# Expert phase: PSUM bank of the gate-row broadcast, and the order of PE work around it

A Trainium2 kernel in raw Bass, reviewed for correctness before it was run.

## The reference

~~~python
import numpy as np
import jax
import jax.numpy as jnp
def _softmax(x, axis=-1):
    return jax.nn.softmax(x, axis=axis)
def _gelu(x):
    return jax.nn.gelu(x, approximate=True)
def _silu(x):
    return jax.nn.silu(x)
def _sigmoid(x):
    return jax.nn.sigmoid(x)
def _layernorm(x, axis=-1, eps=1e-5):
    m = jnp.mean(x, axis=axis, keepdims=True)
    v = jnp.var(x, axis=axis, keepdims=True)
    return (x - m) / jnp.sqrt(v + eps)
def _scatter_add(tgt, idx, src, axis=0):
    return tgt.at[idx].add(src)
def _segment_sum(src, seg, n):
    return jax.ops.segment_sum(src, seg, n)
kernel_name = 'mk_conv_attn_hybrid_d2_conv_nchw384_68fdc5'
def setup_inputs(seed: int = 0):
    np.random.seed(seed)
    _w = jnp.asarray
    def _rec_inputs():
        import jax
        import jax.numpy as jnp
        _gk = jax.random.key(seed)
        x = -0.001003 + 1 * jax.random.normal(jax.random.fold_in(_gk, 1), (4, 384, 32, 32), jnp.float32)
        return x
    x = _rec_inputs()
    def _L0_conv_setup():
        import jax, jax.numpy as jnp
        import numpy as np
        D_MODEL = 192
        D_STATE = 16
        SSM_RATIO = 2.0
        D_INNER = int(SSM_RATIO * D_MODEL)
        DT_RANK = int(np.ceil(D_MODEL / 16))
        K_GROUP = 4
        BATCH, HH, WW = (4, 32, 32)
        DT_MIN, DT_MAX = (0.001, 0.1)
        LN_EPS = 1e-05
        def _cross_scan(x):
            B, D, H, W = x.shape
            x0 = x.reshape(B, D, H * W)
            x1 = jnp.transpose(x, (0, 1, 3, 2)).reshape(B, D, H * W)
            return jnp.stack([x0, x1, x0[..., ::-1], x1[..., ::-1]], axis=1)
        def _cross_merge(ys, H, W):
            B, K, D, L = ys.shape
            y0 = ys[:, 0]
            y2 = ys[:, 2][..., ::-1]
            yt = ys[:, 1] + ys[:, 3][..., ::-1]
            yt = jnp.transpose(yt.reshape(B, D, W, H), (0, 1, 3, 2)).reshape(B, D, L)
            return y0 + y2 + yt
        def _selective_scan(u, dt, A, Bs, Cs):
            dt_l = jnp.moveaxis(dt, -1, 0)
            u_l = jnp.moveaxis(u, -1, 0)
            B_l = jnp.moveaxis(Bs, -1, 0)
            C_l = jnpp_move = jnp.moveaxis(Cs, -1, 0)
            def step(h, inp):
                dtt, ut, bt, ct = inp
                dA = jnp.exp(dtt[..., None] * A)
                h = h * dA + (dtt * ut)[..., None] * bt[:, :, None, :]
                y = jnp.einsum('bkdn,bkn->bkd', h, ct)
                return (h, y)
            h0 = jnp.zeros(u.shape[:3] + (A.shape[-1],), dtype=u.dtype)
            _, ys = jax.lax.scan(step, h0, (dt_l, u_l, B_l, C_l))
            return jnp.moveaxis(ys, 0, -1)
        key = jax.random.key(seed)
        ks = jax.random.split(key, 6)
        x = jax.random.normal(ks[0], (BATCH, D_INNER, HH, WW), dtype=jnp.float32)
        x_proj_weight = jax.random.normal(ks[1], (K_GROUP, DT_RANK + 2 * D_STATE, D_INNER), dtype=jnp.float32) * D_INNER ** (-0.5)
        dt_projs_weight = jax.random.normal(ks[2], (K_GROUP, D_INNER, DT_RANK), dtype=jnp.float32) * DT_RANK ** (-0.5)
        dt = jnp.exp(jax.random.uniform(ks[3], (K_GROUP, D_INNER)) * (np.log(DT_MAX) - np.log(DT_MIN)) + np.log(DT_MIN))
        dt = jnp.clip(dt, 0.0001, None)
        dt_projs_bias = dt + jnp.log(-jnp.expm1(-dt))
        A = jnp.tile(jnp.arange(1, D_STATE + 1, dtype=jnp.float32)[None, :], (K_GROUP * D_INNER, 1))
        A_logs = jnp.log(A)
        Ds = jnp.ones((K_GROUP * D_INNER,), dtype=jnp.float32)
        ln_weight = jnp.ones((D_INNER,), dtype=jnp.float32)
        ln_bias = jnp.zeros((D_INNER,), dtype=jnp.float32)
        return {'x': x, 'x_proj_weight': x_proj_weight, 'dt_projs_weight': dt_projs_weight, 'dt_projs_bias': dt_projs_bias, 'A_logs': A_logs, 'Ds': Ds, 'ln_weight': ln_weight, 'ln_bias': ln_bias}
    _L0_conv_all = _L0_conv_setup()
    _L0_conv_in = {k: v for k, v in _L0_conv_all.items() if k in ('x_proj_weight', 'dt_projs_weight', 'dt_projs_bias', 'A_logs', 'Ds', 'ln_weight', 'ln_bias', )}
    del _L0_conv_all
    def _L1_attn_setup():
        import jax, jax.numpy as jnp
        import numpy as np
        N_EMBD = 384
        BLOCK_SIZE = 256
        HEAD_SIZE = 384
        B, T = (512, 256)
        key = jax.random.key(seed)
        k1, k2, k3, k4 = jax.random.split(key, 4)
        scale = 1.0 / np.sqrt(N_EMBD)
        return {'x': jax.random.normal(k1, (B, T, N_EMBD), dtype=jnp.float32), 'Wq': jax.random.normal(k2, (N_EMBD, HEAD_SIZE), dtype=jnp.float32) * scale, 'Wk': jax.random.normal(k3, (N_EMBD, HEAD_SIZE), dtype=jnp.float32) * scale, 'Wv': jax.random.normal(k4, (N_EMBD, HEAD_SIZE), dtype=jnp.float32) * scale}
    _L1_attn_all = _L1_attn_setup()
    _L1_attn_in = {k: v for k, v in _L1_attn_all.items() if k in ('Wq', 'Wk', 'Wv', )}
    del _L1_attn_all
    def _L1_ffn_setup():
        import jax, jax.numpy as jnp
        import numpy as np
        NUM_EXPERTS = 4
        TOP_K = 2
        DIM = 384
        HID = 4 * DIM
        key = jax.random.key(seed)
        ks = jax.random.split(key, 5)
        B, S = (16, 2048)
        scale_in = 1.0 / np.sqrt(DIM)
        scale_hid = 1.0 / np.sqrt(HID)
        return {'x': jax.random.normal(ks[0], (B, S, DIM), dtype=jnp.float32), 'gate_w': jax.random.normal(ks[1], (DIM, NUM_EXPERTS), dtype=jnp.float32) * scale_in, 'gate_b': jnp.zeros((NUM_EXPERTS,), dtype=jnp.float32), 'w1': jax.random.normal(ks[2], (NUM_EXPERTS, DIM, HID), dtype=jnp.float32) * scale_in, 'b1': jnp.zeros((NUM_EXPERTS, HID), dtype=jnp.float32), 'w2': jax.random.normal(ks[3], (NUM_EXPERTS, HID, DIM), dtype=jnp.float32) * scale_hid, 'b2': jnp.zeros((NUM_EXPERTS, DIM), dtype=jnp.float32)}
    _L1_ffn_all = _L1_ffn_setup()
    _L1_ffn_in = {k: v for k, v in _L1_ffn_all.items() if k in ('gate_w', 'gate_b', 'w1', 'b1', 'w2', 'b2', )}
    del _L1_ffn_all
    return {
        "x": x,
        "L0_conv_x_proj_weight": _L0_conv_in["x_proj_weight"],
        "L0_conv_dt_projs_weight": _L0_conv_in["dt_projs_weight"],
        "L0_conv_dt_projs_bias": _L0_conv_in["dt_projs_bias"],
        "L0_conv_A_logs": _L0_conv_in["A_logs"],
        "L0_conv_Ds": _L0_conv_in["Ds"],
        "L0_conv_ln_weight": _L0_conv_in["ln_weight"],
        "L0_conv_ln_bias": _L0_conv_in["ln_bias"],
        "L1_attn_Wq": _L1_attn_in["Wq"],
        "L1_attn_Wk": _L1_attn_in["Wk"],
        "L1_attn_Wv": _L1_attn_in["Wv"],
        "L1_ffn_gate_w": _L1_ffn_in["gate_w"],
        "L1_ffn_gate_b": _L1_ffn_in["gate_b"],
        "L1_ffn_w1": _L1_ffn_in["w1"],
        "L1_ffn_b1": _L1_ffn_in["b1"],
        "L1_ffn_w2": _L1_ffn_in["w2"],
        "L1_ffn_b2": _L1_ffn_in["b2"],
    }
def reference(x, L0_conv_x_proj_weight, L0_conv_dt_projs_weight, L0_conv_dt_projs_bias, L0_conv_A_logs, L0_conv_Ds, L0_conv_ln_weight, L0_conv_ln_bias, L1_attn_Wq, L1_attn_Wk, L1_attn_Wv, L1_ffn_gate_w, L1_ffn_gate_b, L1_ffn_w1, L1_ffn_b1, L1_ffn_w2, L1_ffn_b2):
    import jax
    import jax.numpy as jnp
    def _L0_conv_ref(x, x_proj_weight, dt_projs_weight, dt_projs_bias, A_logs, Ds, ln_weight, ln_bias):
        import jax, jax.numpy as jnp
        import numpy as np
        D_MODEL = 192
        D_STATE = 16
        SSM_RATIO = 2.0
        D_INNER = int(SSM_RATIO * D_MODEL)
        DT_RANK = int(np.ceil(D_MODEL / 16))
        K_GROUP = 4
        BATCH, HH, WW = (4, 32, 32)
        DT_MIN, DT_MAX = (0.001, 0.1)
        LN_EPS = 1e-05
        def _cross_scan(x):
            B, D, H, W = x.shape
            x0 = x.reshape(B, D, H * W)
            x1 = jnp.transpose(x, (0, 1, 3, 2)).reshape(B, D, H * W)
            return jnp.stack([x0, x1, x0[..., ::-1], x1[..., ::-1]], axis=1)
        def _cross_merge(ys, H, W):
            B, K, D, L = ys.shape
            y0 = ys[:, 0]
            y2 = ys[:, 2][..., ::-1]
            yt = ys[:, 1] + ys[:, 3][..., ::-1]
            yt = jnp.transpose(yt.reshape(B, D, W, H), (0, 1, 3, 2)).reshape(B, D, L)
            return y0 + y2 + yt
        def _selective_scan(u, dt, A, Bs, Cs):
            dt_l = jnp.moveaxis(dt, -1, 0)
            u_l = jnp.moveaxis(u, -1, 0)
            B_l = jnp.moveaxis(Bs, -1, 0)
            C_l = jnpp_move = jnp.moveaxis(Cs, -1, 0)
            def step(h, inp):
                dtt, ut, bt, ct = inp
                dA = jnp.exp(dtt[..., None] * A)
                h = h * dA + (dtt * ut)[..., None] * bt[:, :, None, :]
                y = jnp.einsum('bkdn,bkn->bkd', h, ct)
                return (h, y)
            h0 = jnp.zeros(u.shape[:3] + (A.shape[-1],), dtype=u.dtype)
            _, ys = jax.lax.scan(step, h0, (dt_l, u_l, B_l, C_l))
            return jnp.moveaxis(ys, 0, -1)
        B, D, H, W = x.shape
        K = x_proj_weight.shape[0]
        N = D_STATE
        R = dt_projs_weight.shape[-1]
        L = H * W
        xs = _cross_scan(x)
        x_dbl = jnp.einsum('bkdl,kcd->bkcl', xs, x_proj_weight)
        dts, Bs, Cs = (x_dbl[:, :, :R], x_dbl[:, :, R:R + N], x_dbl[:, :, R + N:])
        dts = jnp.einsum('bkrl,kdr->bkdl', dts, dt_projs_weight)
        A = -jnp.exp(A_logs.astype(jnp.float32)).reshape(K, D, N)
        dt = jax.nn.softplus(dts.astype(jnp.float32) + dt_projs_bias.astype(jnp.float32)[None, :, :, None])
        u = xs.astype(jnp.float32)
        Bs = Bs.astype(jnp.float32)
        Cs = Cs.astype(jnp.float32)
        ys = _selective_scan(u, dt, A, Bs, Cs)
        ys = ys + Ds.astype(jnp.float32).reshape(K, D)[None, :, :, None] * u
        y = _cross_merge(ys, H, W).reshape(B, D, H, W)
        yc = jnp.transpose(y, (0, 2, 3, 1))
        mu = jnp.mean(yc, axis=-1, keepdims=True)
        var = jnp.mean((yc - mu) ** 2, axis=-1, keepdims=True)
        yc = (yc - mu) * jax.lax.rsqrt(var + LN_EPS) * ln_weight + ln_bias
        y = jnp.transpose(yc, (0, 3, 1, 2)).astype(x.dtype)
        return jax.nn.gelu(y, approximate=False)
    def _L1_attn_ref(x, Wq, Wk, Wv):
        import jax, jax.numpy as jnp
        import numpy as np
        N_EMBD = 384
        BLOCK_SIZE = 256
        HEAD_SIZE = 384
        B, T = (512, 256)
        q = jnp.einsum('btc,ch->bth', x, Wq)
        k = jnp.einsum('btc,ch->bth', x, Wk)
        v = jnp.einsum('btc,ch->bth', x, Wv)
        scale = k.shape[-1] ** (-0.5)
        scores = jnp.einsum('bth,bsh->bts', q, k) * scale
        t = q.shape[1]
        causal = jnp.tril(jnp.ones((t, t), dtype=bool))
        scores = jnp.where(causal, scores, -jnp.inf)
        attn = jax.nn.softmax(scores, axis=-1)
        out = jnp.einsum('bts,bsh->bth', attn, v)
        return out
    def _L1_ffn_ref(x, gate_w, gate_b, w1, b1, w2, b2):
        import jax, jax.numpy as jnp
        import numpy as np
        NUM_EXPERTS = 4
        TOP_K = 2
        DIM = 384
        HID = 4 * DIM
        scores = jnp.einsum('bsd,de->bse', x, gate_w) + gate_b
        probs = jax.nn.softmax(scores, axis=-1)
        topk_vals, topk_idx = jax.lax.top_k(probs, TOP_K)
        mask = jnp.sum(jax.nn.one_hot(topk_idx, NUM_EXPERTS, dtype=probs.dtype), axis=-2)
        masked = probs * mask
        masked = masked / (jnp.sum(masked, axis=-1, keepdims=True) + 1e-09)
        h = jax.nn.gelu(jnp.einsum('bsd,edh->ebsh', x, w1) + b1[:, None, None, :], approximate=False)
        y = jnp.einsum('ebsh,ehd->ebsd', h, w2) + b2[:, None, None, :]
        out = jnp.einsum('bse,ebsd->bsd', masked, y)
        return out
    def _gn(v, G=32, eps=1e-5):
        B_, C_, H_, W_ = v.shape
        g = v.reshape(B_, G, C_ // G, H_, W_)
        m = jnp.mean(g, axis=(2, 3, 4), keepdims=True)
        s = jnp.var(g, axis=(2, 3, 4), keepdims=True)
        return ((g - m) / jnp.sqrt(s + eps)).reshape(v.shape)
    def _ln_c(v, eps=1e-6):
        m = jnp.mean(v, axis=1, keepdims=True)
        s = jnp.var(v, axis=1, keepdims=True)
        return (v - m) / jnp.sqrt(s + eps)
    def _ln_t(v, eps=1e-5):
        m = jnp.mean(v, axis=-1, keepdims=True)
        s = jnp.var(v, axis=-1, keepdims=True)
        return (v - m) / jnp.sqrt(s + eps)
    def _to_tokens(v):
        B_, C_, H_, W_ = v.shape
        return v.reshape(B_, C_, H_ * W_).transpose(0, 2, 1)
    def _from_tokens(t, like):
        B_, C_, H_, W_ = like.shape
        return t.transpose(0, 2, 1).reshape(B_, C_, H_, W_)
    x = x + _L0_conv_ref(_gn(x), L0_conv_x_proj_weight, L0_conv_dt_projs_weight, L0_conv_dt_projs_bias, L0_conv_A_logs, L0_conv_Ds, L0_conv_ln_weight, L0_conv_ln_bias)
    t = _to_tokens(x)
    t = t + _L1_attn_ref(_ln_t(t), L1_attn_Wq, L1_attn_Wk, L1_attn_Wv)
    t = t + _L1_ffn_ref(_ln_t(t), L1_ffn_gate_w, L1_ffn_gate_b, L1_ffn_w1, L1_ffn_b1, L1_ffn_w2, L1_ffn_b2)
    x = _from_tokens(t, x)
    return x
_drawn_inputs = setup_inputs
def setup_inputs(seed=0):
    import zlib
    import numpy as np
    out = dict(_drawn_inputs(seed))
    spreads = {'L0_conv_Ds': (1.0, 0.2),
     'L0_conv_ln_weight': (1.0, 0.2),
     'L0_conv_ln_bias': (0.0, 0.1),
     'L1_ffn_gate_b': (0.0, 0.1),
     'L1_ffn_b1': (0.0, 0.1),
     'L1_ffn_b2': (0.0, 0.1)}
    factors = {}
    for name, (base, spread) in spreads.items():
        noise = np.random.default_rng([zlib.crc32(name.encode()), seed]).standard_normal(out[name].shape)
        drawn = base * np.exp(spread * noise) if base else spread * noise
        out[name] = jnp.asarray(drawn.astype(out[name].dtype))
    for name, factor in factors.items():
        out[name] = (out[name] * factor).astype(out[name].dtype)
    return out
~~~

## The kernel before

This version passed the check below.

Parts that the change does not touch are left out, as marked.

~~~python
from contextlib import ExitStack
import concourse.bass as bass
from concourse import mybir
F32 = mybir.dt.float32
BF16 = mybir.dt.bfloat16
ALU = mybir.AluOpType
ACT = mybir.ActivationFunctionType
AX = mybir.AxisListType
P = 128
NB, C, HH, WW = 4, 384, 32, 32
L = HH * WW
CT = C // P
HALF = 512
NH = L // HALF
K, N, R = 4, 16, 12
BC = 2 * N
TT = L // P
NE, HID = 4, 4 * C
PAIRS = HID // (2 * P)
GROUP = C // 32
EPS = 1e-5
MASKED = -1e30
RING = 3
SCALE = float(C) ** -0.5
DTB, ALOG, DSK, LNW, LNB, CHAN = 0, K, K + K * N, 2 * K + K * N, 2 * K + K * N + 1, 2 * K + K * N + 2
def build(nc, x, xpw, dtw, chan, wqkv, gate_w, gate_b, b1, b2, wpk, gmat, lower, out):
    with ExitStack() as ctx:
        def sb(name, shape, dt=F32):
            return ctx.enter_context(nc.sbuf_tensor(name, shape, dt))
        def sem(name):
            return ctx.enter_context(nc.semaphore(name))
# ... lines 32 to 46 left out
        ytmp = sb("ytmp", [P, CT, HALF])
        gbc = sb("gbc", [P, HALF])
        small = sb("small", [P, L + C + NE * P + P])
        gt = small[0:NE, 0:L]
        b2_sb = small[0:NE, L:L + C]
        sel4 = small[0:NE, L + C:L + C + NE * P].rearrange("p (e n) -> p e n", e=NE)
        selc = small[0:NE, L + C + NE * P:]
        dtw_sb = small[3 * BC:3 * BC + R, 0:K * C].rearrange("p (k c) -> p k c", k=K)
        ident = sb("ident", [P, P])
# ... lines 56 to 77 left out
        ps = ctx.enter_context(nc.psum_tensor("ps", [P, 8 * HALF], F32))
        def banks(a, n=1):
            return ps[:, a * HALF:(a + n) * HALF]
        PB, PM, PH, PY = 0, 2, 3, 5
        PO = 7
        BLOCKS = [(j, o) for j in range(CT) for o in range(CT) if abs(j - o) <= 1]
# ... lines 84 to 165 left out
        sel_copy = sem("expert_row_selected")
        gbc_full = sem("gate_row_full")
        gbc_copy = sem("gate_row_copied")
        y_read = sem("expert_out_read")
        x1_ffn = sem("x1_from_experts")
        out_done = sem("out_stored")
        CONST_LOADS = 6
        GN_STEPS, SPLIT_STEPS, GATE_STEPS = 12, 6, 14
        MISC_K = NH + 2 * N
        SUM_PE = 2
        AHEAD = N - 6
        GN_K = 1
        T_NORM, T_KV, T_TILE, T_GATE = 3, 4, 7, 16
        SIDE = T_GATE + 4
        KV = TT + CT * NH
        E_B = NE * NH
        PAIRS_B = E_B * PAIRS
# ... lines 183 to 190 left out
        def is_int(i, value):
            return isinstance(i, int) and i == value
        def first_of_all(b, k):
            return is_int(b, 0) and k == 0
        def following(b, k):
            if k + 1 < K:
# ... lines 197 to 323 left out
        def _(act):
# ... lines 325 to 341 left out
            def group_mean(b):
                act.wait_ge(misc_full, sums_use(b, 0) + 1)
                act.activation(gmean[:], banks(PM)[:, 0:CT], ACT.Copy).then_inc(misc_free, 1)
            def group_rstd(b):
                act.wait_ge(misc_full, sums_use(b, 1) + 1)
# ... lines 347 to 349 left out
            def copy_rows(b, k, s):
# ... lines 351 to 353 left out
                act.activation(xd[0:3 * BC + R, s * HALF:(s + 1) * HALF], banks(PM)[0:3 * BC + R, :],
                               ACT.Copy).then_inc(misc_free, 1)
            def step_tile(b, k, j):
                kk = b * K + k
# ... lines 358 to 364 left out
                act.wait_ge(dt_read, kk * CT + (j + 1))
                act.activation(tmp[:, j, :], dt[:, j, :], ACT.Abs).then_inc(dt_abs, 1)
                act.wait_ge(dt_abs, kk * CT + (j + 1))
                act.activation(tmp[:, j, :], tmp[:, j, :], ACT.Exp, scale=-1.0).then_inc(sp_exp, 1)
            def steps(b, k):
                kk = b * K + k
                step_exp(b, k, 0)
                for j in range(1, CT):
                    step_tile(b, k, j)
                    step_exp(b, k, j)
                c_row(b, k, 0, 0)
                act.wait_ge(dbu_done, kk * (N * CT) + 1)
                for j in range(CT):
                    act.wait_ge(sp_exp, kk * CT + (j + 1))
                    act.activation(dtu[:, j, :], tmp[:, j, :], ACT.Ln, bias=one_c[:, 0:1]).then_inc(sp_ln, 1)
                act.wait_ge(sp_corr, kk * CT + CT)
            def decay(b, k, n, j):
                if isinstance(n, int) and n == 0:
                    if j == 1:
                        act.wait_ge(dt_pool, (b * K + k) + 1)
                    else:
                        act.wait_ge(dt_dve, (b * K + k) * 2 + (j // 2 + 1))
                act.wait_ge(scan_done, ((b * K + k) * N + n) * CT + (j + 1))
                act.wait_ge(c_dve, 2)
                act.activation(by_rows(da[:, j, :], k), rows(dt[:, j, :]), ACT.Exp,
                               scale=nega[:, j, bass.ds(n + k * N, 1)]).then_inc(da_done, 1)
            def c_half(b, k, n, par, s):
                if s == 0 and not (first_of_all(b, k) and isinstance(n, int) and n == 0):
                    act.wait_ge(hc_done, ((b * K + k) * N + n - 1) * CT + 1)
                act.wait_ge(misc_full, c_use(b, k, n) + (s + 1))
                act.activation(by_rows(cbc[:, par, :], k)[:, s * (HH // NH):(s + 1) * (HH // NH), :],
                               rows(banks(PM)), ACT.Copy).then_inc(misc_free, 1)
            def decays(b, k, n):
                after = following(b, k) if isinstance(n, int) else None
                for j in range(CT):
                    decay(b, k, n, j)
                    if after and n == N - 1 and j == 0:
                        step_tile(*after, 0)
                if after and n == N - 1:
                    steps(*after)
                if after and n - (AHEAD + 1) in range(NH):
                    copy_rows(*after, n - (AHEAD + 1))
                if k == GN_K and not is_int(b, NB - 1):
                    if is_int(n, AHEAD + 3):
                        group_mean(b + 1)
                    if is_int(n, AHEAD + 4):
                        group_rstd(b + 1)
            def state(b, k, n, par):
                decays(b, k, n)
                if not is_int(n, N - 1):
                    c_row(b, k, n + 1, 1 - par)
            def c_row(b, k, n, par):
                for s in range(NH):
                    c_half(b, k, n, par, s)
            def scan_gelu(b):
                for j in range(CT):
                    act.wait_ge(ln_out, b * (3 * NH) + NH)
                    act.activation(x1[:, j, :], x1[:, j, :], ACT.Gelu, scale=ch[:, j, LNW:LNW + 1],
                                   bias=ch[:, j, LNB:LNB + 1]).then_inc(ssm_act, 1)
            def kv_copies(b, i0, i1):
                for i in range(i0, i1):
                    act.wait_ge(kv_full, b * KV + (i + 1))
                    src = banks(PH + i % 2)
                    if i < TT:
                        act.activation(vv[:, i, :], src[:, 0:C], ACT.Copy).then_inc(kv_copy, 1)
                    else:
                        o, s = (i - TT) // NH, (i - TT) % NH
                        act.activation(kt[:, o, s * HALF:(s + 1) * HALF], src, ACT.Copy).then_inc(kv_copy, 1)
            def q_tile(b, i):
                act.wait_ge(q_full, b * TT + (i + 1))
                act.activation(qt[:], banks(PO)[:, 0:C].rearrange("p (t n) -> p t n", t=CT), ACT.Copy).then_inc(q_copy, 1)
            def probs(b, i):
                w = (i + 1) * P
                act.wait_ge(sm_step, b * (3 * TT) + 3 * (i + 1))
                if i >= 2:
                    act.wait_ge(pt_full, b * TT + (i - 1))
                act.activation(prob[i % 2][:, 0:w], banks(PY, 2)[:, 0:w], ACT.Exp, scale=SCALE,
                               bias=nbias[:, i % 2:i % 2 + 1], accum_out=rsum[:, i % 2:i % 2 + 1]).then_inc(p_exp, 1)
            def turned(b, i):
                w = (i + 1) * P
                act.wait_ge(pt_full, b * TT + (i + 1))
                if i >= 1:
                    act.wait_ge(o_full, b * TT + i)
                act.activation(pt[:, 0:w], banks(PH, 2)[:, 0:w], ACT.Copy).then_inc(pt_copy, 1)
            def gate_exp(b):
                act.wait_ge(g_step, b * GATE_STEPS + 3)
                act.activation(gp, gs, ACT.Exp).then_inc(g_exp, 1)
            def gate_rows(b):
                act.wait_ge(g_turn, b + 1)
                act.activation(gt, banks(PY, 2)[0:NE, :], ACT.Copy).then_inc(g_copy, 1)
            def gate_row(b, q):
                if q % PAIRS != 1:
                    return
                ec = q // PAIRS
                act.wait_ge(gbc_full, b * E_B + (ec + 1))
                act.activation(gbc[:], banks(PY), ACT.Copy).then_inc(gbc_copy, 1)
            def activate(b, q):
                e, chunk, p = q // (NH * PAIRS), q // PAIRS % NH, q % PAIRS
                if p == 0 and chunk == 0:
                    act.activation(selc, sel4[:, e, :], ACT.Copy).then_inc(sel_copy, 1)
                act.wait_ge(pair_used, b * PAIRS_B + (q + RING - 1))
                for s in range(2):
                    col = 2 * (e * PAIRS + p) + s
                    act.wait_ge(l1_full, b * (2 * PAIRS_B) + (2 * q + s + 1))
                    act.activation(hid[:, p % 2, s, :], banks(PH + s), ACT.Gelu,
                                   bias=b1_sb[:, col:col + 1]).then_inc(gelu_done, 1)
            def side(b, m):
                if m == 0:
                    norm_squares(b * 3, x1, tmp)
                if m == 1:
                    norm_rstd(b * 3, scan_rstd)
                if m == 2:
                    scan_gelu(b)
                if m == T_NORM:
                    norm_squares(b * 3 + 1, xln, tmp)
                    norm_rstd(b * 3 + 1, rstd)
                if T_KV <= m <= T_TILE:
                    first, last = kv_part(m)
                    kv_copies(b, max(first - 2, 0), min(last - 2, KV))
                i = m - T_TILE
                if i == 0:
                    q_tile(b, 0)
                if 1 <= i + 1 < TT:
                    q_tile(b, i + 1)
                if 1 <= i <= TT:
                    turned(b, i - 1)
                if 0 <= i < TT:
                    probs(b, i)
                if m == T_GATE:
                    norm_squares(b * 3 + 2, xln, spare)
                    norm_rstd(b * 3 + 2, rstd)
                if m == T_GATE + 1:
                    gate_exp(b)
                if m == T_GATE + 2:
                    gate_rows(b)
            def beside(b):
                for k in range(K):
                    for n in range(N):
                        m = k * N + n
                        if m < SIDE:
                            state(b, k, n, n % 2)
                            side(b - 1, m)
                            continue
                        decays(b, k, n)
                        for i, q in enumerate(pairs_at(m)):
                            activate(b - 1, q)
                            if i == 0 and n < N - 1:
                                c_row(b, k, n + 1, 1 - n % 2)
                            gate_row(b - 1, q)
            group_mean(0)
            group_rstd(0)
            copy_rows(0, 0, 0)
            copy_rows(0, 0, 1)
            step_tile(0, 0, 0)
            steps(0, 0)
            for k in range(K):
                state(0, k, 0, 0)
                state(0, k, 1, 1)
                with act.Fori(2, AHEAD, 2) as n:
                    state(0, k, n, 0)
                    state(0, k, n + 1, 1)
                for n in range(AHEAD, N):
                    state(0, k, n, n % 2)
            with act.Fori(1, NB - 1) as b:
                beside(b)
            beside(NB - 1)
            for m in range(SIDE):
                side(NB - 1, m)
            for q in range(PAIRS_B):
                activate(NB - 1, q)
                gate_row(NB - 1, q)
        @block.vector
        def _(dve):
            for s in (x1_ssm, split_step, dtu_dve, misc_free, hc_done, gelu_done, dbu_done, y_read, x1_ffn, out_done):
                dve.sem_inc(s, 1)
            dve.sem_inc(scan_done, CT)
            dve.sem_inc(acc_done, CT)
            dve.sem_inc(acc_pe, SUM_PE)
            dve.sem_inc(pair_used, RING)
            dve.wait_ge(c_exp, 1)
            dve.tensor_scalar(nega, nega, -1.0, None, ALU.mult).then_inc(c_dve, 1)
            dve.tensor_reduce(dsum[:], ch[:, :, DSK:DSK + K], AX.X, ALU.add).then_inc(c_dve, 1)
            dve.wait_ge(c_dve, 2)
            def norm_centre(c, src, dst, bank):
                for s in range(NH):
                    dve.wait_ge(ln_mean, c * NH + (s + 1))
                    dve.tensor_tensor(half(dst, s), half(src, s), tiles(banks(bank + s)), ALU.subtract
                                      ).then_inc(ln_cent, 1)
            def norm_scale(c, dst, r):
                for s in range(NH):
                    dve.wait_ge(ln_rstd, c * NH + (s + 1))
# ... lines 556 to 634 left out
            def scans(b, k, n, lag=False):
                g = (b * K + k) * N + n
                for j in range(CT):
                    if j == SUM_PE and lag:
                        last_sum(k, n - 1)
                    dve.wait_ge(da_done, g * CT + (j + 1))
                    dve.wait_ge(dbu_done, g * CT + (j + 2))
                    if is_int(b, 0) and j < SUM_PE:
                        dve.wait_ge(acc_pe, g * SUM_PE + (j + 1))
                    else:
# ... lines 645 to 654 left out
            def sums(b, k, n):
# ... lines 656 to 663 left out
                for j in range(CT):
                    if k == 0 and is_int(n, 0):
                        dve.wait_ge(acc_init, b * CT + (j + 1))
                    dve.wait_ge(hc_done, g * CT + (j + 2))
                    dve.tensor_tensor(rows(acc[:, j, :]), rows(acc[:, j, :]), by_rows(h[:, j, :], k),
                                      ALU.add).then_inc(acc_done, 1)
            def slot(b, k, n, side):
                after = following(b, k)
                more = not is_int(b, NB - 1)
                scans(b, k, n, is_int(b, 0))
                side(0)
                if after and n == AHEAD and k == K - 1:
                    dve.wait_ge(dtu_pool, b * K + K)
                    dve.wait_ge(dtu_dve, b * (2 * K) + (2 * K + 1))
                    norm_image(b + 1, spare)
                if after and n == AHEAD + 3:
                    split_rows(*after)
                if n + 1 < N:
                    inputs(b, k, n + 1)
                side(1)
                if after and n == N - 1:
                    correction(*after, 0)
                    correction(*after, 1)
                sums(b, k, n)
                if more and k == GN_K and n == AHEAD + 1:
                    channel_stats(b + 1, spare)
                if more and k == GN_K and n == AHEAD + 3:
                    spread(b + 1)
                if after and n == N - 1:
                    correction(*after, 2)
                    steps(*after)
# ... lines 695 to 700 left out
            def maximum(b, i):
                w, s0, r = (i + 1) * P, b * (3 * TT), i % 2
                sc = banks(PY, 2)
                dve.wait_ge(s_full, b * TT + (i + 1))
                dve.tensor_tensor(sc[:, i * P:w], sc[:, i * P:w], tri[:], ALU.add).then_inc(sm_step, 1)
# ... lines 706 to 752 left out
            def second_biases(b):
                for i in range(CT * NH):
                    dve.wait_ge(b2_full, b * (CT * NH) + (i + 1))
                    t = x1[:, i // NH, (i % NH) * HALF:(i % NH + 1) * HALF]
                    dve.tensor_tensor(t, t, banks(PH + i % 5), ALU.add).then_inc(b2_add, 1)
            def expert_out(b, ec):
                g = b * E_B + ec
                dve.wait_ge(pair_used, g * PAIRS + (PAIRS + RING))
                dve.wait_ge(gbc_copy, g + 1)
                dve.wait_ge(x1_ffn, g + 1)
                dve.tensor_tensor(ytmp[:], banks(PY, CT).rearrange("p (t n) -> p t n", t=CT),
                                  gbc[:].unsqueeze(1).broadcast_to([P, CT, HALF]), ALU.mult).then_inc(y_read, 1)
                dve.wait_ge(y_read, g + 2)
                chunk = ec % NH
                t = x1[:, :, chunk * HALF:(chunk + 1) * HALF]
                dve.tensor_tensor(t, t, ytmp[:], ALU.add).then_inc(x1_ffn, 1)
            def side(b, m, part, scan=True):
                i = m - T_TILE
                if part == 0 and m == T_NORM:
                    norm_centre(b * 3 + 1, x1, xln, PY)
                if part == 0 and m == T_GATE:
                    norm_centre(b * 3 + 2, x1, xln, PY)
                if part == 1:
                    if 0 <= i < TT:
                        maximum(b, i)
                    if m == 0:
                        dve.wait_ge(out_done, b * 16 + 1)
                        norm_centre(b * 3, acc, x1, PY)
                        if scan:
                            dve.wait_ge(ln_cent, b * (3 * NH) + NH)
# ... lines 783 to 800 left out
            def experts(b, m):
                for q in pairs_at(m):
                    if q > PAIRS and q % PAIRS == 1:
                        expert_out(b, q // PAIRS - 1)
            def beside(b):
                for k in range(K):
                    for n in range(N):
                        m = k * N + n
                        if m < SIDE:
                            slot(b, k, n, lambda part: side(b - 1, m, part))
                        else:
                            slot(b, k, n, lambda part: experts(b - 1, m) if part == 0 else None)
                    if following(b, k):
                        inputs(*following(b, k), 0, True)
                expert_out(b - 1, E_B - 1)
            channel_stats(0, u)
# ... lines 817 to 822 left out
            steps(0, 0)
            inputs(0, 0, 0, True)
            for k in range(K):
                scans(0, k, 0)
                inputs(0, k, 1)
                with dve.Fori(1, AHEAD) as n:
                    scans(0, k, n, True)
                    inputs(0, k, n + 1)
                for n in range(AHEAD, N):
                    slot(0, k, n, lambda part: None)
                inputs(*following(0, k), 0, True)
            with dve.Fori(1, NB - 1) as b:
                beside(b)
            beside(NB - 1)
            for m in range(SIDE):
                for part in range(3):
                    side(NB - 1, m, part, False)
            for ec in range(E_B):
                expert_out(NB - 1, ec)
        @block.tensor
        def _(pe):
# ... lines 844 to 876 left out
            def step_tile(b, k, j):
# ... lines 878 to 883 left out
                for s in range(NH):
                    mm = pe.matmul(banks(PB + s), dtw_sb[:, k, j * P:(j + 1) * P],
                                   xd[3 * BC:3 * BC + R, s * HALF:(s + 1) * HALF], start=True, stop=True)
                mm.then_inc(dt_full, 1)
            def b_row(b, k, n):
                kk = b * K + k
                S = bcs[0:3 * BC, k % 2, :]
                pe.wait_ge(split_step, kk * SPLIT_STEPS + (SPLIT_STEPS + 1))
                if isinstance(n, int) and n == 0:
                    pe.wait_ge(dt_read, kk * CT + CT)
                else:
                    pe.wait_ge(dbu_done, (kk * N + n) * CT + 1)
                for s in range(NH):
                    mm = pe.matmul(banks(PB + s), sel[0:3 * BC, bass.ds(n, 1), :].rearrange("p a n -> p (a n)"),
                                   S[:, s * HALF:(s + 1) * HALF], start=True, stop=True)
                mm.then_inc(b_full, 1)
            def c_half(b, k, n, s):
                pe.wait_ge(misc_free, c_use(b, k, n) + (s + 1))
                pe.matmul(banks(PM), sel[0:3 * BC, bass.ds(n + N, 1), :].rearrange("p a n -> p (a n)"),
                          bcs[0:3 * BC, k % 2, s * HALF:(s + 1) * HALF], start=True, stop=True).then_inc(misc_full, 1)
            def state_rows(b, k, n):
                b_row(b, k, n)
                c_half(b, k, n, 0)
                c_half(b, k, n, 1)
            def start_sum():
                pe.wait_ge(acc_init, SUM_PE)
                for j in range(SUM_PE):
                    for s in range(NH):
                        pe.matmul(banks(PH + j * NH + s), ident[:], acc[:, j, s * HALF:(s + 1) * HALF],
                                  start=True, stop=False)
            def sum_state(k, n):
                g, last = k * N + n, k == K - 1 and is_int(n, N - 1)
                for j in range(SUM_PE):
                    pe.wait_ge(hc_done, g * CT + (j + 2))
# ... lines 918 to 922 left out
            def next_direction(b, k, n):
                after = following(b, k)
                if after and n - AHEAD in range(NH):
                    make_rows(*after, n - AHEAD)
                if k == GN_K and not is_int(b, NB - 1):
                    if n == AHEAD + 2:
                        group_sums(b + 1, 0)
                    if n == AHEAD + 3:
                        group_sums(b + 1, 1)
                if after and n == N - 2:
                    step_tile(*after, 0)
            def before_slot(b, k, n):
# ... lines 935 to 966 left out
            def scores(b, i):
                w = (i + 1) * P
                if i == 0:
                    pe.wait_ge(kv_copy, b * KV + KV)
                else:
                    pe.wait_ge(p_exp, b * TT + i)
                pe.wait_ge(q_copy, b * TT + (i + 1))
                for a in range(0, w, HALF):
                    z = min(w, a + HALF)
                    for c in range(CT):
                        mm = pe.matmul(banks(PY, 2)[:, a:z], qt[:, c, :], kt[:, c, a:z],
                                       start=(c == 0), stop=(c == CT - 1))
                mm.then_inc(s_full, 1)
            def turn(b, i):
                pe.wait_ge(p_norm, b * (2 * TT) + (2 * i + 2))
                for s in range(i + 1):
                    mm = pe.transpose(banks(PH, 2)[:, s * P:(s + 1) * P], prob[i % 2][:, s * P:(s + 1) * P], ident[:])
                mm.then_inc(pt_full, 1)
            def attend(b, i):
                if i >= 1:
                    pe.wait_ge(x1_attn, b * TT + i)
                pe.wait_ge(q_copy, b * TT + min(i + 3, TT))
                pe.wait_ge(pt_copy, b * TT + (i + 1))
                for o in range(CT):
                    for s in range(i + 1):
                        mm = pe.matmul(banks(PO)[:, o * P:(o + 1) * P], vv[:, s, o * P:(o + 1) * P],
                                       pt[:, s * P:(s + 1) * P], start=(s == 0), stop=(s == i))
                mm.then_inc(o_full, 1)
            def gate_scores(b):
                pe.wait_ge(ln_out, b * (3 * NH) + 3 * NH)
                for t in range(TT):
                    for c in range(CT):
                        mm = pe.matmul(banks(PO)[:, t * NE:(t + 1) * NE], xln[:, c, t * P:(t + 1) * P], gw_sb[:, c, :],
                                       start=(c == 0), stop=(c == CT - 1))
                mm.then_inc(g_full, 1)
            def gate_turn(b):
                pe.wait_ge(g_norm, b * 2 + 2)
                for t in range(TT):
                    mm = pe.transpose(banks(PY, 2)[0:NE, t * P:(t + 1) * P], gp[:, t, :], ident[:])
                mm.then_inc(g_turn, 1)
            def second_biases(b):
                pe.wait_ge(g_copy, b + 1)
                pe.wait_ge(b2_load, b * 16 + 16)
                for i in range(CT * NH):
                    if i == 5:
                        pe.wait_ge(b2_add, b * (CT * NH) + 1)
                    pe.matmul(banks(PH + i % 5), b2_sb[:, i // NH * P:(i // NH + 1) * P],
                              gt[:, (i % NH) * HALF:(i % NH + 1) * HALF], start=True, stop=True).then_inc(b2_full, 1)
            def side(b, m):
                if m == 0:
                    pe.wait_ge(acc_done, b * (K * N * CT) + (K * N * CT + CT))
                    pe.wait_ge(y_read, b * E_B + 1)
                    norm_mean(PY, acc)
                if m == 1:
                    norm_var(b * 3, tmp)
                if m == T_NORM - 1:
                    pe.wait_ge(x1_ssm, b * CT + (CT + 1))
                    norm_mean(PY, x1)
                if m == T_NORM:
                    norm_var(b * 3 + 1, tmp)
                if m == T_KV:
                    pe.wait_ge(wq_full, b * 16 + 16)
                    pe.wait_ge(ln_out, b * (3 * NH) + 2 * NH)
                if T_KV <= m < T_TILE:
                    kv_groups(b, *kv_part(m))
                i = m - T_TILE
                if 0 <= i < TT:
                    scores(b, i)
                if 0 <= i + 1 < TT:
                    q_tile(b, i + 1)
                if 1 <= i <= TT:
                    turn(b, i - 1)
                    attend(b, i - 1)
                if m == T_GATE - 1:
                    pe.wait_ge(x1_attn, b * TT + TT)
                    norm_mean(PY, x1)
                if m == T_GATE:
                    norm_var(b * 3 + 2, spare)
                if m == T_GATE + 1:
                    gate_scores(b)
                if m == T_GATE + 2:
                    gate_turn(b)
                if m == T_GATE + 3:
                    second_biases(b)
            def expert_step(b, e, chunk, p, lag, slot=None):
                ec = (b * NE + e) * NH + chunk
                cols = slice(chunk * HALF, (chunk + 1) * HALF)
                w1 = ring[:, p % RING, 0:CT * 2 * P].rearrange("p (t n) -> p t n", t=CT)
                pe.wait_ge(w_full[p % RING], ec * (16 * PAIRS // RING) + 16 * (p // RING + 1))
                pe.wait_ge(gelu_done, ec * (2 * PAIRS) + (2 * p + 1))
                for s in range(2):
                    for c in range(CT):
                        mm = pe.matmul(banks(PH + s), w1[:, c, s * P:(s + 1) * P], xln[:, c, cols],
                                       start=(c == 0), stop=(c == CT - 1))
                    mm.then_inc(l1_full, 1)
                split = slot and slot[2] < N - 1 and p != 1
                if slot:
                    between(*slot, 0, NH // 2 if split else NH)
                inner = (lambda: between(*slot, NH // 2, NH)) if split else None
                if p == 1:
                    pe.wait_ge(y_read, ec + 1)
                    if chunk == 0:
                        pe.wait_ge(sel_copy, b * NE + (e + 1))
                    pe.matmul(banks(PY), selc, gt[:, cols], start=True, stop=True).then_inc(gbc_full, 1)
                if p == 0:
                    if lag:
                        expert_second(ec - 1, PAIRS - 1, inner)
                    elif inner:
                        inner()
                else:
                    expert_second(ec, p - 1, inner)
            def expert_second(ec, p, inner=None):
                w2 = ring[:, p % RING, CT * 2 * P:].rearrange("p (t n) -> p t n", t=2)
                if p == 0:
                    pe.wait_ge(gbc_copy, ec + 1)
                pe.wait_ge(gelu_done, ec * (2 * PAIRS) + (2 * p + 3))
                for o in range(CT):
                    for s in range(2):
                        mm = pe.matmul(banks(PY + o), w2[:, s, o * P:(o + 1) * P], hid[:, p % 2, s, :],
                                       start=(p == 0 and s == 0), stop=(p == PAIRS - 1 and s == 1))
                    if o == 0 and inner:
                        inner()
                mm.then_inc(pair_used, 1)
            def beside(b):
                for k in range(K):
                    for n in range(N):
                        m = k * N + n
                        before_slot(b, k, n)
                        if m < SIDE:
                            between(b, k, n)
                            if n < N - 2:
                                next_direction(b, k, n)
                            side(b - 1, m)
                            if n == N - 2:
                                next_direction(b, k, n)
                            continue
                        for i, q in enumerate(pairs_at(m)):
                            if q == 0:
                                pe.wait_ge(b2_add, (b - 1) * (CT * NH) + CT * NH)
                            expert_step(b - 1, q // (NH * PAIRS), q // PAIRS % NH, q % PAIRS, q > 0,
                                        (b, k, n) if i == 0 else None)
                        next_direction(b, k, n)
                expert_second((b - 1) * E_B + (E_B - 1), PAIRS - 1)
            group_sums(0, 0)
            group_sums(0, 1)
            make_rows(0, 0, 0)
            make_rows(0, 0, 1)
            step_tile(0, 0, 0)
            step_tile(0, 0, 1)
            step_tile(0, 0, 2)
            state_rows(0, 0, 0)
            start_sum()
            for k in range(K):
                with pe.Fori(0, AHEAD) as n:
                    state_rows(0, k, n + 1)
                    sum_state(k, n)
                for n in range(AHEAD, N):
                    before_slot(0, k, n)
                    between(0, k, n)
                    sum_state(k, n)
                    next_direction(0, k, n)
            with pe.Fori(1, NB - 1) as b:
                beside(b)
            beside(NB - 1)
            for m in range(SIDE):
                side(NB - 1, m)
            pe.wait_ge(b2_add, NB * CT * NH)
            for e in range(NE):
                for chunk in range(NH):
                    for p in range(PAIRS):
                        expert_step(NB - 1, e, chunk, p, e + chunk + p > 0)
            expert_second(NB * E_B - 1, PAIRS - 1)
_INS = ["x", "xpw", "dtw", "chan", "wqkv", "gate_w", "gate_b", "b1", "b2", "wpk", "gmat", "lower"]
def kernel(**inputs):
    import numpy as np
    import concourse.bacc as bacc
    from concourse.bass_utils import run_bass_kernel_spmd
    a = {k: np.ascontiguousarray(v) for k, v in inputs.items()}
    proj = a["L0_conv_x_proj_weight"].transpose(2, 0, 1)
    rows = proj[:, :, R:]
    per_channel = [a["L0_conv_dt_projs_bias"].T,
                   a["L0_conv_A_logs"].reshape(K, C, N).transpose(1, 0, 2).reshape(C, K * N),
                   a["L0_conv_Ds"].reshape(K, C).T, a["L0_conv_ln_weight"][:, None], a["L0_conv_ln_bias"][:, None]]
    w1 = a["L1_ffn_w1"].reshape(NE, CT, P, PAIRS, 2 * P).transpose(0, 3, 2, 1, 4).reshape(NE * PAIRS, P, CT * 2 * P)
    w2 = a["L1_ffn_w2"].reshape(NE, PAIRS, 2, P, C).transpose(0, 1, 3, 2, 4).reshape(NE * PAIRS, P, 2 * C)
    groups = np.arange(C) // GROUP
    gmat = (groups[:, None] == groups[None]).astype(np.float32) / np.float32(GROUP)
    data = {
        "x": a["x"].reshape(NB, C, L),
        "xpw": np.concatenate([rows, rows, rows, proj[:, :, :R]], axis=2),
        "dtw": a["L0_conv_dt_projs_weight"].transpose(2, 0, 1),
        "chan": np.concatenate(per_channel, axis=1),
        "wqkv": np.stack([a["L1_attn_Wq"], a["L1_attn_Wk"], a["L1_attn_Wv"]], axis=1),
        "gate_w": a["L1_ffn_gate_w"],
        "gate_b": np.repeat(a["L1_ffn_gate_b"][None], P, axis=0),
        "b1": a["L1_ffn_b1"].reshape(NE, 2 * PAIRS, P).transpose(2, 0, 1).reshape(P, NE * 2 * PAIRS),
        "b2": a["L1_ffn_b2"],
        "wpk": np.concatenate([w1, w2], axis=2),
        "gmat": np.stack([gmat[j * P:(j + 1) * P, o * P:(o + 1) * P]
                          for j in range(CT) for o in range(CT) if abs(j - o) <= 1]),
        "lower": np.repeat(np.tril(np.ones((NE, NE), np.float32), -1)[None], P, axis=0),
    }
    nc = bacc.Bacc("TRN2", target_bir_lowering=False, num_devices=1)
    arrays, aps = {}, []
    for name in _INS:
        arr = np.ascontiguousarray(data[name])
        arrays[f"in_{name}"] = arr
        aps.append(nc.dram_tensor(f"in_{name}", arr.shape, mybir.dt.from_np(arr.dtype), kind="ExternalInput").ap())
    out = nc.dram_tensor("out_0", (NB, C, L), F32, kind="ExternalOutput").ap()
    build(nc, *aps, out)
    r = run_bass_kernel_spmd(nc, [arrays], core_ids=[0])
    return r.results[0]["out_0"].reshape(NB, C, HH, WW)
~~~

## The change

The gate row that scales each expert's output is broadcast by a matmul into PSUM and copied to `gbc` by ScalarE before the second expert layer starts to accumulate there. The change puts that broadcast in the last of the three output banks, so the first two output tiles of pair 0 no longer wait for the copy; only the third does. With the wait that late, the step with `p == 1` can also split the C-row matmuls of the state scan around its first output tile, as the other steps already do. The aim is to have TensorE stall less on ScalarE.

~~~diff
--- before.py
+++ after.py
@@ -456,9 +456,9 @@
                 if q % PAIRS != 1:
                     return
                 ec = q // PAIRS
                 act.wait_ge(gbc_full, b * E_B + (ec + 1))
-                act.activation(gbc[:], banks(PY), ACT.Copy).then_inc(gbc_copy, 1)
+                act.activation(gbc[:], banks(PY + CT - 1), ACT.Copy).then_inc(gbc_copy, 1)
             def activate(b, q):
                 e, chunk, p = q // (NH * PAIRS), q // PAIRS % NH, q % PAIRS
                 if p == 0 and chunk == 0:
                     act.activation(selc, sel4[:, e, :], ACT.Copy).then_inc(sel_copy, 1)
@@ -1058,17 +1058,17 @@
                     for c in range(CT):
                         mm = pe.matmul(banks(PH + s), w1[:, c, s * P:(s + 1) * P], xln[:, c, cols],
                                        start=(c == 0), stop=(c == CT - 1))
                     mm.then_inc(l1_full, 1)
-                split = slot and slot[2] < N - 1 and p != 1
+                split = slot and slot[2] < N - 1
                 if slot:
                     between(*slot, 0, NH // 2 if split else NH)
                 inner = (lambda: between(*slot, NH // 2, NH)) if split else None
                 if p == 1:
                     pe.wait_ge(y_read, ec + 1)
                     if chunk == 0:
                         pe.wait_ge(sel_copy, b * NE + (e + 1))
-                    pe.matmul(banks(PY), selc, gt[:, cols], start=True, stop=True).then_inc(gbc_full, 1)
+                    pe.matmul(banks(PY + CT - 1), selc, gt[:, cols], start=True, stop=True).then_inc(gbc_full, 1)
                 if p == 0:
                     if lag:
                         expert_second(ec - 1, PAIRS - 1, inner)
                     elif inner:
@@ -1076,12 +1076,12 @@
                 else:
                     expert_second(ec, p - 1, inner)
             def expert_second(ec, p, inner=None):
                 w2 = ring[:, p % RING, CT * 2 * P:].rearrange("p (t n) -> p t n", t=2)
-                if p == 0:
-                    pe.wait_ge(gbc_copy, ec + 1)
                 pe.wait_ge(gelu_done, ec * (2 * PAIRS) + (2 * p + 3))
                 for o in range(CT):
+                    if p == 0 and o == CT - 1:
+                        pe.wait_ge(gbc_copy, ec + 1)
                     for s in range(2):
                         mm = pe.matmul(banks(PY + o), w2[:, s, o * P:(o + 1) * P], hid[:, p % 2, s, :],
                                        start=(p == 0 and s == 0), stop=(p == PAIRS - 1 and s == 1))
                     if o == 0 and inner:
~~~

## The check

The check is the build for the chip, then a run in the instruction-level simulator with its race detector on. The run must end, and the outputs must be finite and agree with the reference within bounds. The ways it can end:

A. it passes
B. a data race: two accesses to the same memory (SBUF, PSUM or DRAM) that nothing orders, a PSUM bank conflict among them
C. a semaphore race: a wait that different increments can meet, or an increment or clear that is not ordered with a wait and can change what the wait sees
D. deadlock or hang: instructions wait on each other for ever, whether the build finds the cycle, the simulator stops, or the run times out
E. NaN or inf turns up in an output or on the way
F. wrong values: finite, but they differ from the reference by more than the check allows
G. a read of memory that was never written or still holds another tile's data, or an access out of bounds
H. the build refuses the kernel: no space, an operand or instruction that the hardware rules do not allow, or a check of the builder such as low-precision accumulation
I. the chip stops the program with an error

## The review, before the run

**Banks.** `PY + CT - 1` is 5 + 3 - 1 = 7, which is also `PO`. The experts use banks 3 and 4 for layer one and 5 to 7 for outputs; the scan beside them uses 0 to 2.

**Bank 7 before the broadcast.**
- `q_tile`, `attend` and `gate_scores` use it earlier in `side`. `second_biases` then writes it at i = 4 (`PH + i % 5`), and DVE reads it.
- `pe.wait_ge(b2_add, (b - 1) * (CT * NH) + CT * NH)` at q = 0 closes that read. The tail has `NB * CT * NH`.
- Between experts, DVE reads banks 5 to 7 in `expert_out(ec - 1)`. `y_read` starts at 1, so that multiply brings it to ec + 1, exactly what `pe.wait_ge(y_read, ec + 1)` asks before the broadcast.

**Bank 7 after the broadcast.** ScalarE reads it after `gbc_full` reaches ec + 1. The next PE write there is o = 2 of `expert_second(ec, 0)`, which now waits for `gbc_copy` at ec + 1. Every pair 0 passes that line, in the loop and in the tail.

**Banks 5 and 6 without the early wait.** ScalarE no longer reads bank 5 for the gate row. Between experts, the remaining reader is `expert_out(ec - 1)`, closed by the same `y_read` wait, which precedes `expert_second(ec, 0)` in PE order. The `gate_turn` read of banks 5 and 6 is closed by `g_copy` in `second_biases`.

**Deadlock: the place that deserves the least trust.** ScalarE's order in a slot with p = 1 at i = 0 is `decays`, `activate`, C half 0, C half 1, `gate_row`. The old order would have locked with a split, because PE would wait for `gbc_copy` before it issued half 1. The new PE order is:
1. layer one, then C half 0;
2. the `y_read` wait, then the broadcast;
3. o = 0, then C half 1;
4. o = 1, then the `gbc_copy` wait, then o = 2.

Half 1 comes before the `gbc_copy` wait, so ScalarE can reach `gate_row`. Half 1 itself waits for the half 0 copy. That copy needs `activate(p = 1)`, whose `pair_used` threshold is q + 2. With the initial 3, this means pair 5 of the previous chunk, which PE issued in step p = 0, or at the end of `beside` when that chunk is an image's last.

Half 1 now also follows the `y_read` wait. DVE reaches `expert_out(ec - 1)` in part 0 of the slot, after `scans(b, k, n)` alone. Those scans need `da_done` of state n, issued before `activate`, and `dbu_done` of state n, which `inputs` produced a slot earlier. Neither needs the C row of state n + 1, so there is no cycle.

**Other slot shapes.**
- 48 pairs over 44 slots give some slots two pairs. With p = 1 at i = 1, `slot` is None and there is no inner part; ScalarE has already done its C row.
- At n = N - 1 `split` is false, as before.
- In the tail ScalarE runs `activate` then `gate_row`, matching PE.

**Counts.** `gbc_full` and `gbc_copy` still rise once per chunk, and `pair_used` once per pair. `inner` does not touch the local `mm`, so `then_inc(pair_used, 1)` stays on the last output matmul. The order of `misc_full` uses is still half 0, half 1, then `next_direction`.

**`gbc` and `selc`.** ScalarE overwrites `gbc` only after `gbc_full`, which follows the `y_read` of its last reader. `selc` is rewritten only after the previous `gate_row` saw its matmul done. Both are unchanged.

**Accumulation bits.** The Trainium skill's PSUM page says that a starting matmul clears the written bits of its whole bank in the quadrants it writes. The broadcast starts and stops in bank 7 while no sum is open there: pair 5 of the previous chunk is finished and read, and o = 2 opens with its own start. The inner C half writes bank 2 only.

**Numerics and shapes.** The operands, the [128, 512] shape and the sum order are the same; only the bank differs.

**Remaining risk.** The bodies of `between`, `before_slot` and the Pool stream are not shown. The same split already runs for every other p.

A 92%, B 2%, C 1%, D 3%, E 0.3%, F 1%, G 0.3%, H 0.3%, I 0.1%.

Forecast: A.

## The result

The version passed the check.

## Which parts matter

Each of these was run through the same check:

- the change without its part at lines 1070 to 1070 (from `pe.matmul(banks(PY), selc, gt[:, cols], start=True, stop=True).then_in`) of the kernel before: gave wrong values ("output 0 (4, 384, 32, 32): relative error 5.692e-01 (under 2e-2 is asked for); farthest at (0, 339, 21, 11): 8.891619682312012 for -1.6473186016082764")
- the change without its part at lines 1080 to 1084 (from `if p == 0:`) of the kernel before: deadlocked ("DeadlockException: Deadlock detected! / simulate(): machine quiescent with 7 timeline(s) still parked — deadlock: /   core 0 I-15677: parked on SemWait { wait: SyncWait { sync_type: semaphore, id: 173, ant_name: Some("gate_row_copied"), wait_mode: sem_ge_reg, wait_value: None, wait_reg: Some("PE_tmp_15669") }, receive_overhead_ns: 12 }")

## Why

The change moves the gate-row broadcast to bank `PY + CT - 1` = 5 + 3 - 1 = 7. It also narrows the wait on ScalarE's copy to the one output tile that shares this bank. It holds because three edits agree: the bank written, the bank read, and the place of the wait. A fourth edit, the split at `p == 1`, relies on that place.

**Writer and reader name the same bank.** PE now writes `banks(PY + CT - 1)` with `selc`, and ScalarE copies `banks(PY + CT - 1)` into `gbc`. The run without the matmul's part decides this. PE then broadcasts into bank 5 while ScalarE copies bank 7, which holds whatever was last written there. By code order that is the previous chunk's third output tile, or a second-bias product for an image's first chunk. The semaphores are still satisfied, so nothing stops, and the result was a relative error of 5.692e-01.

**Bank 7 is free when the broadcast arrives.** `expert_out` for chunk ec - 1 reads banks 5 to 7. `y_read` starts at 1 and rises once per chunk, so that read brings it to ec + 1. The broadcast waits for exactly this: `pe.wait_ge(y_read, ec + 1)`. The last accumulation of the previous chunk is issued in step `p == 0`, or at the end of `beside` when that chunk is an image's last, in either case before the broadcast, so the broadcast's `start=True` cuts into no open sum.

**Bank 7 is held until ScalarE has read it.** The next PE write there is `o == 2` of `expert_second(ec, 0)`, now behind `if p == 0 and o == CT - 1:` and its wait on `gbc_copy`. Tiles 0 and 1 use banks 5 and 6, which the gate row no longer touches. Moving the wait while leaving both sides in bank 5 would let `o == 0` write under ScalarE's read (not run).

**The split at `p == 1` does not close a cycle.** ScalarE's order, where this pair comes first in its slot and n < N - 1, is:
1. `activate`;
2. C half 0;
3. C half 1, which waits on `misc_full`;
4. `gate_row`, which raises `gbc_copy`.

PE's order after the change is:
1. C half 0;
2. the broadcast;
3. tile 0;
4. C half 1, through `inner()`;
5. tile 1;
6. the wait on `gbc_copy`;
7. tile 2.

PE issues C half 1 before it waits, so ScalarE can get past it and reach `gate_row`.

The run without the moved wait shows the slip. PE's `gbc_copy` wait then stands at the head of `expert_second`, before tile 0 and so before C half 1. ScalarE's `gate_row` stands after its own wait for half 1. PE therefore waits for a copy that ScalarE reaches only after a matmul that PE has not issued. The tool reports a timeline parked on "gate_row_copied". Its `sem_ge_reg` mode with register `PE_tmp_15669` fits the loop body under `pe.Fori(1, NB - 1)`, where the count depends on `b`.

**What stays unsettled.** No run is shown without the ScalarE bank edit or without the split edit alone. From the code, leaving out only the ScalarE edit would make it copy bank 5 while tile 0 may be written there (not run). Leaving out only the split edit should be safe, since both C halves then precede the broadcast (not run). The bodies of `between` and `pairs_at` are left out above. No timing is shown, so whether PE stalls less is open.

## On a chip

The Trainium skill's PSUM page says that a TensorE write meeting a ScalarE read in the same bank and quadrant raises an error on the chip and mostly gives the reader wrong data. Here the code keeps them apart with `gbc_full` and `gbc_copy`, both raised by the producing instructions themselves, while tiles 0 and 1 lie in other banks. No chip run or timing is shown, so correct results on hardware and any gain in speed remain open.

## The review in hindsight

The forecast was right, and the deciding step was writing out both engines' orders for a slot with p = 1 at i = 0. It concluded "Half 1 comes before the `gbc_copy` wait, so ScalarE can reach `gate_row`", and said that "The old order would have locked with a split". The run without the moved wait deadlocked on exactly that semaphore.

The bank accounting was right too. It found that `PY + CT - 1` coincides with `PO`, traced the earlier users of bank 7, and matched `y_read` with numbers. It did not spell out that a mismatch between PE's bank and ScalarE's bank could pass every wait and show only as wrong numbers.

A small gap is real. The listed PE order skips `pe.wait_ge(gelu_done, ec * (2 * PAIRS) + (2 * p + 3))`, which C half 1 now also follows. It is harmless. For p = 0 it asks for 12·ec + 3, which is the initial 1, the 12 of each earlier chunk and the two of this chunk's pair 0. ScalarE issues those in `activate` for pair 0, before it reaches pair 1. The listed order also leaves out the `sel_copy` wait at chunk 0, which ScalarE likewise meets in `activate` for pair 0.

## What to carry to other kernels

When a broadcast or scratch result moves to another PSUM bank, change the writer, the reader and the wait that guards the bank's next write together; a mismatch of banks can satisfy every semaphore and show only as wrong values. When work is moved between two waits on one engine, write out both engines' orders and check that nothing the other engine needs first now stands behind a wait on that engine. Here a wait left ahead of tile 0, and so ahead of C half 1, turned a legal split into a deadlock.
